# Start-up and phase-boundary rework: input DMAs and constants moved, first routing pass reordered on every engine, idle matmuls added on the tensor engine

A Trainium2 kernel in raw Bass, reviewed for correctness before it was run.

## The reference

~~~python
import numpy as np
import jax
import jax.numpy as jnp
def _softmax(x, axis=-1):
    return jax.nn.softmax(x, axis=axis)
def _gelu(x):
    return jax.nn.gelu(x, approximate=True)
def _silu(x):
    return jax.nn.silu(x)
def _sigmoid(x):
    return jax.nn.sigmoid(x)
def _layernorm(x, axis=-1, eps=1e-05):
    m = jnp.mean(x, axis=axis, keepdims=True)
    v = jnp.var(x, axis=axis, keepdims=True)
    return (x - m) / jnp.sqrt(v + eps)
def _scatter_add(tgt, idx, src, axis=0):
    return tgt.at[idx].add(src)
def _segment_sum(src, seg, n):
    return jax.ops.segment_sum(src, seg, n)
kernel_name = 'mk_macaron_d1_jaxref_r8_bac1ad'
def setup_inputs(seed: int=0):
    np.random.seed(seed)
    _w = jnp.asarray
    def _L0_attn_setup():
        import jax, jax.numpy as jnp
        import numpy as np
        N_HEADS = 16
        EPS = 1e-06
        key = jax.random.key(seed)
        ks = jax.random.split(key, 10)
        B, T, D = (2, 256, 128)
        x = jax.random.normal(ks[0], (B, T, D), dtype=jnp.float32)
        norm_w = jnp.ones((D,), dtype=jnp.float32)
        bound = float(np.sqrt(6.0 / (D + D)))
        def lin(k):
            return jax.random.uniform(k, (D, D), dtype=jnp.float32, minval=-bound, maxval=bound)
        Wq, Wk, Wv, Wo = (lin(ks[1]), lin(ks[2]), lin(ks[3]), lin(ks[4]))
        bq = jnp.zeros((D,), dtype=jnp.float32)
        bk = jnp.zeros((D,), dtype=jnp.float32)
        bv = jnp.zeros((D,), dtype=jnp.float32)
        bo = jnp.zeros((D,), dtype=jnp.float32)
        return {'x': x, 'norm_w': norm_w, 'Wq': Wq, 'bq': bq, 'Wk': Wk, 'bk': bk, 'Wv': Wv, 'bv': bv, 'Wo': Wo, 'bo': bo}
    _L0_attn_in = _L0_attn_setup()
    def _L0_ffn_setup():
        import jax, jax.numpy as jnp
        import numpy as np
        D_MODEL = 128
        MLP_DIM = 512
        N_EXPERTS = 8
        B, T = (4, 128)
        key = jax.random.key(seed)
        ks = jax.random.split(key, 7)
        scale_in = (1.0 / D_MODEL) ** 0.5
        scale_out = (1.0 / MLP_DIM) ** 0.5
        bound_g = (1.0 / D_MODEL) ** 0.5
        w_gate = jax.random.uniform(ks[0], (D_MODEL, N_EXPERTS), minval=-bound_g, maxval=bound_g, dtype=jnp.float32)
        b_gate = jax.random.uniform(ks[1], (N_EXPERTS,), minval=-bound_g, maxval=bound_g, dtype=jnp.float32)
        W1 = jax.random.uniform(ks[2], (N_EXPERTS, D_MODEL, MLP_DIM), minval=-scale_in, maxval=scale_in, dtype=jnp.float32)
        b1 = jnp.zeros((N_EXPERTS, MLP_DIM), dtype=jnp.float32)
        W2 = jax.random.uniform(ks[3], (N_EXPERTS, MLP_DIM, D_MODEL), minval=-scale_out, maxval=scale_out, dtype=jnp.float32)
        b2 = jnp.zeros((N_EXPERTS, D_MODEL), dtype=jnp.float32)
        x = jax.random.normal(ks[4], (B, T, D_MODEL), dtype=jnp.float32)
        return {'x': x, 'w_gate': w_gate, 'b_gate': b_gate, 'W1': W1, 'b1': b1, 'W2': W2, 'b2': b2}
    _L0_ffn_in = _L0_ffn_setup()
    _d = {'L0_attn_x': _L0_attn_in['x'], 'L0_attn_norm_w': _L0_attn_in['norm_w'], 'L0_attn_Wq': _L0_attn_in['Wq'], 'L0_attn_bq': _L0_attn_in['bq'], 'L0_attn_Wk': _L0_attn_in['Wk'], 'L0_attn_bk': _L0_attn_in['bk'], 'L0_attn_Wv': _L0_attn_in['Wv'], 'L0_attn_bv': _L0_attn_in['bv'], 'L0_attn_Wo': _L0_attn_in['Wo'], 'L0_attn_bo': _L0_attn_in['bo'], 'L0_ffn_w_gate': _L0_ffn_in['w_gate'], 'L0_ffn_b_gate': _L0_ffn_in['b_gate'], 'L0_ffn_W1': _L0_ffn_in['W1'], 'L0_ffn_b1': _L0_ffn_in['b1'], 'L0_ffn_W2': _L0_ffn_in['W2'], 'L0_ffn_b2': _L0_ffn_in['b2']}
    _x0 = _d['L0_attn_x']
    _d['L0_attn_x'] = jax.random.normal(jax.random.fold_in(jax.random.key(seed), 1), (8, 256, 128), dtype=_x0.dtype)
    del _x0
    return _d
def reference(L0_attn_x, L0_attn_norm_w, L0_attn_Wq, L0_attn_bq, L0_attn_Wk, L0_attn_bk, L0_attn_Wv, L0_attn_bv, L0_attn_Wo, L0_attn_bo, L0_ffn_w_gate, L0_ffn_b_gate, L0_ffn_W1, L0_ffn_b1, L0_ffn_W2, L0_ffn_b2):
    def _L0_attn_ref(x, norm_w, Wq, bq, Wk, bk, Wv, bv, Wo, bo):
        import jax, jax.numpy as jnp
        import numpy as np
        N_HEADS = 16
        EPS = 1e-06
        B, T, D = x.shape
        H = N_HEADS
        hd = D // H
        xn = x * jax.lax.rsqrt(jnp.mean(x * x, axis=-1, keepdims=True) + EPS) * norm_w
        q = (xn @ Wq.T + bq).reshape(B, T, H, hd).transpose(0, 2, 1, 3)
        k = (xn @ Wk.T + bk).reshape(B, T, H, hd).transpose(0, 2, 1, 3)
        v = (xn @ Wv.T + bv).reshape(B, T, H, hd).transpose(0, 2, 1, 3)
        scale = 1.0 / jnp.sqrt(jnp.asarray(hd, dtype=x.dtype))
        scores = jnp.einsum('bhqd,bhkd->bhqk', q, k) * scale
        causal = jnp.triu(jnp.ones((T, T), dtype=bool), k=1)
        scores = jnp.where(causal, jnp.asarray(-jnp.inf, dtype=scores.dtype), scores)
        attn = jax.nn.softmax(scores, axis=-1)
        out = jnp.einsum('bhqk,bhkd->bhqd', attn, v)
        out = out.transpose(0, 2, 1, 3).reshape(B, T, D)
        out = out @ Wo.T + bo
        return xn + out
    def _L0_ffn_ref(x, w_gate, b_gate, W1, b1, W2, b2):
        import jax, jax.numpy as jnp
        import numpy as np
        D_MODEL = 128
        MLP_DIM = 512
        N_EXPERTS = 8
        B, T = (4, 128)
        b, t, d = x.shape
        x_flat = x.reshape(b * t, d)
        logits = x_flat @ w_gate + b_gate
        probs = jax.nn.softmax(logits, axis=-1)
        route_p = jnp.max(probs, axis=-1)
        route_idx = jnp.argmax(probs, axis=-1)
        h = jnp.einsum('nd,edm->enm', x_flat, W1) + b1[:, None, :]
        h = jax.nn.relu(h)
        y = jnp.einsum('enm,emd->end', h, W2) + b2[:, None, :]
        n = b * t
        out = y[route_idx, jnp.arange(n)] * route_p[:, None]
        return out.reshape(b, t, d)
    x = L0_attn_x
    x = x + 0.5 * _L0_ffn_ref(_layernorm(x, axis=-1), L0_ffn_w_gate, L0_ffn_b_gate, L0_ffn_W1, L0_ffn_b1, L0_ffn_W2, L0_ffn_b2)
    x = x + _L0_attn_ref(_layernorm(x, axis=-1), L0_attn_norm_w, L0_attn_Wq, L0_attn_bq, L0_attn_Wk, L0_attn_bk, L0_attn_Wv, L0_attn_bv, L0_attn_Wo, L0_attn_bo)
    x = x + 0.5 * _L0_ffn_ref(_layernorm(x, axis=-1), L0_ffn_w_gate, L0_ffn_b_gate, L0_ffn_W1, L0_ffn_b1, L0_ffn_W2, L0_ffn_b2)
    return x
_drawn_inputs = setup_inputs
def setup_inputs(seed=0):
    import zlib
    import numpy as np
    out = dict(_drawn_inputs(seed))
    spreads = {'L0_attn_norm_w': (1.0, 0.2),
     'L0_attn_bq': (0.0, 0.8),
     'L0_attn_bk': (0.0, 0.8),
     'L0_attn_bv': (0.0, 0.1),
     'L0_attn_bo': (0.0, 0.1),
     'L0_ffn_b1': (0.0, 0.8),
     'L0_ffn_b2': (0.0, 0.424)}
    factors = {'L0_ffn_b_gate': 6.653}
    for name, (base, spread) in spreads.items():
        noise = np.random.default_rng([zlib.crc32(name.encode()), seed]).standard_normal(out[name].shape)
        drawn = base * np.exp(spread * noise) if base else spread * noise
        out[name] = jnp.asarray(drawn.astype(out[name].dtype))
    for name, factor in factors.items():
        out[name] = (out[name] * factor).astype(out[name].dtype)
    return out
~~~

## The kernel before

This version passed the check below.

Parts that the change does not touch are left out, as marked.

~~~python
from contextlib import ExitStack
import numpy as np
import concourse.bass as bass
from concourse import mybir
F32 = mybir.dt.float32
BF16 = mybir.dt.bfloat16
I32 = mybir.dt.int32
U32 = mybir.dt.uint32
ALU = mybir.AluOpType
ACT = mybir.ActivationFunctionType
AX = mybir.AxisListType
P = 128
D = 128
B, T = 8, 256
NT = B * T // P
NQ = NT // 4
NE, HID = 8, 512
HC = HID // P
NS = NT + NE - 1
WCOLS = HID + HC + D
ECOLS = WCOLS + HC * D
SPL = 3
RING = 12
OUT = 6
WRING = 3
NTOK = NT * P
CAP = NTOK + P
RW = 2 * D + 2
ID, PR = 2 * D, 2 * D + 1
REGIONS = NE * CAP
GATE = ([(0, 4, 0, 2, 0), (4, 8, 1, 3, 0), (8, 12, 0, 4, 0), (12, 16, 1, 4, 4 * NE)],
        [(0, 4, 0, 0, 0), (4, 8, 1, 0, 4 * NE), (8, 12, 0, 0, 0), (12, 14, 2, 4, 0), (14, 16, 3, 2, 0)])
CHUNK = ([(0, 4, 1, 2, 6), (4, 8, 2, 3, 7), (8, 16, 4, 4, 6)],
         [(0, 8, 2, 0, 1), (8, 12, 3, 0, 1), (12, 14, 4, 4, 5), (14, 16, 5, 2, 4)])
CNT_BANK = (2, 3)
LATE_UNITS = [(0, 4), (4, 8), (8, 12), (12, 14), (14, 16)]
NH, HD = 16, 8
NPAIR = NH // 2
BLK = 6
JROWS = BLK * HD
SROWS = 2 * JROWS
MROW = SROWS
KROWS = MROW + 3
NEG1_PAIR = -1082081408
LN_EPS, RMS_EPS = 1e-5, 1e-6
NEG = -1e30
SCALE = 1.0 / float(np.sqrt(np.float32(HD)))
C_ID, C_UP, C_MS, C_ONE, C_J, C_REV, C_BASE, C_PADR = 0, 128, 256, 384, 512, 528, 536, 544
C_T = C_PADR + NE
C_ROW = C_T + NS
C_IDS = C_ROW + NS
C_PAD = C_IDS + NT
C_END = C_PAD + 1
def constants():
    c = np.zeros((P, C_END), np.float32)
    i = np.arange(P)
    c[:, C_ID:C_ID + P] = np.eye(P)
    c[:, C_UP:C_UP + P] = i[:, None] < i[None, :]
    c[:, C_MS:C_MS + P] = np.where(i[None, :] > i[:, None], NEG, 0)
    c[:, C_ONE:C_ONE + P] = 1
    c[:, C_J:C_J + NT] = P * np.arange(NT) + REGIONS
    c[:, C_REV:C_REV + NE] = NE - np.arange(NE)
    c[:, C_BASE:C_BASE + NE] = CAP * np.arange(NE) + 1
    c[:, C_PADR:C_PADR + NE] = CAP * np.arange(NE) + 1 - REGIONS
    c[:, C_T:C_T + NS] = np.arange(NS)
    c[:, C_ROW:C_ROW + NS] = P * np.arange(NS) + 1
    c[:, C_IDS:C_IDS + NT] = P * np.arange(NT) + i[:, None]
    c[:, C_PAD] = NTOK + i
    return c
def build(nc, x_in, wqkvo, cols_in, rows_in, w_gate, experts_in, const_in, out):
    ctx = ExitStack()
    with ctx:
        def sb(name, shape, dt=F32):
            return ctx.enter_context(nc.sbuf_tensor(name, shape, dt))
        def sem(name):
            return ctx.enter_context(nc.semaphore(name))
        def sems(name, n):
            return [sem(f"{name}{i}") for i in range(n)]
        bank = [ctx.enter_context(nc.psum_tensor(f"bank{i}", [P, 512], F32)) for i in range(8)]
        row = sb("row", [P, NT, RW])
        xn = row[:, :, 0:D]
        x = row[:, :, D:2 * D]
        pad = sb("pad", [P, RW])
        cst = sb("cst", [P, C_END])
        cb = sb("cb", [P, C_J], BF16)
        wt = sb("wt", [P, 4, D])
        cols = sb("cols", [P, 3])
        rows = sb("rows", [P, 4 * D])
        experts = sb("experts", [P, NE, ECOLS])
        wg = sb("wg", [D, NE])
        ident = cst[:, C_ID:C_ID + P]
        ident_b = cb[:, C_ID:C_ID + P]
        norm_w, bv, bo = (rows[:, i * D:(i + 1) * D] for i in range(3))
        b_gate = sb("b_gate", [P, NE])[:, :]
        mhalf = sb("mhalf", [P, 4])
        st6 = sb("st6", [P, NT, 6])
        mv = sb("mv", [P, NT, 2])
        vs = sb("vs", [P, NT])
        nb = sb("nb", [P, NT])
        rs = sb("rs", [P, NT])
        gT = sb("gT", [P, 2, 512])
        lg = sb("lg", [P, NT, NE])
        sh = sb("sh", [P, NT, NE])
        ex = sb("ex", [P, NT, NE])
        mx = sb("mx", [P, NT])
        den = sb("den", [P, NT])
        oh = sb("oh", [P, NT, NE])
# ... lines 108 to 115 left out
        slotf = sb("slotf", [P, NT])
        slot = sb("slot", [P, NT], U32)
        gtj = sb("gtj", [P, NE, NT])
        ntl = sb("ntl", [P, NE])
# ... lines 120 to 156 left out
        disp_d = [nc.dram_tensor(f"disp_d{f}", [REGIONS + 1, RW], F32, kind="Internal").ap() for f in range(2)]
        x_d = nc.dram_tensor("x_d", [NTOK, D], F32, kind="Internal").ap()
        sp_d = nc.dram_tensor("sp_d", [B * 2 * BLK * P, T], BF16, kind="Internal").ap()
# ... lines 160 to 243 left out
        def loaded(engine, ap, top):
# ... lines 245 to 247 left out
            return values
        def scattered(f, k, n):
            return 16 * (f * len(range(k, NS, OUT)) + n)
        def units(n):
            return LATE_UNITS if n == 2 else [(4 * q, 4 * q + 4) for q in range(NQ)]
        MM_BANK = dict(skip_group_check=True)
        block = ctx.enter_context(nc.Block())
        t_rows = BLK * P
        @block.sync
        def _(sp):
            xv = x_in.rearrange("(t p) d -> p t d", p=P)
            for q in range(NQ):
                sp.dma_start(x[:, 4 * q:4 * q + 4, :], xv[:, 4 * q:4 * q + 4, :]).then_inc(x_in_s[q], 16)
            sp.dma_start(rows[:, :], rows_in.partition_broadcast(P)).then_inc(attw_s, 16)
            sp.dma_start(wt[:, :, :], wqkvo).then_inc(attw_s, 16)
            sp.dma_start(cols[:, :], cols_in).then_inc(attw_s, 16)
            for e in range(NE):
                sp.dma_start(experts[:, e, :], experts_in[e * P:(e + 1) * P, :]).then_inc(e_all, 16)
            def tok_view(dram, q):
                return dram[4 * q * P:4 * (q + 1) * P, :].rearrange("(t p) d -> p t d", p=P)
            def pad_rows(f, experts_):
                sp.wait_ge(pad_s, 2)
                sp.wait_ge(r_pad[f], 1)
                for e, r in zip(experts_, loaded(mybir.EngineType.SP, padi[0:1, experts_.start:experts_.stop],
                                                 REGIONS + 1 - P)):
                    sp.dma_start(disp_d[f][bass.ds(r, P), :], pad[:, :]).then_inc(d_pad[f], 16)
            def tile_loads(f):
                sp.wait_ge(r_row[f], 1)
                rows_ = loaded(mybir.EngineType.SP, rowi[0:1, 0:4], REGIONS + 1 - P)
                sp.wait_ge(d_tok[f], 16 * NT)
                sp.wait_ge(d_pad[f], 16 * NE)
                for t in range(NS):
                    if t >= RING:
                        sp.wait_ge(e_st[(t - RING) % OUT], scattered(f, (t - RING) % OUT, (t - RING) // OUT + 1))
                    sp.dma_start(xs_sb[:, t % RING, :], disp_d[f][bass.ds(rows_[t % 4], P), :]
                                 ).then_inc(e_xs[t % RING], 16)
                    if t % 4 == 3:
                        rows_ = loaded(mybir.EngineType.SP, rowi[0:1, t + 1:min(t + 5, NS)], REGIONS + 1 - P)
            def all_scattered(f):
                for k in range(OUT):
                    sp.wait_ge(e_st[k], scattered(f, k, len(range(k, NS, OUT))))
            def split_stores(*seqs):
                for b in seqs:
                    q = b // 2
                    sp.wait_ge(q_spl, q + 1)
                    toks = slice(b % 2 * T, (b % 2 + 1) * T)
                    for t, first, last in ((0, spl[:, q % SPL, 0:1, 0, toks].broadcast_to((P, 3, T)),
                                            spl[:, q % SPL, 1:4, 0, toks]),
                                           (1, spl[:, q % SPL, 1:4, 1, toks], spl[:, q % SPL, 0:3, 1, toks])):
                        dst = sp_d[(2 * b + t) * t_rows:(2 * b + t + 1) * t_rows, :].rearrange(
                            "(c r) n -> r c n", c=BLK)
                        sp.dma_start(dst[:, 0:3, :], first).then_inc(q_std[q], 16)
                        sp.dma_start(dst[:, 3:6, :], last).then_inc(q_std[q], 16)
            def stack_load(b, k, half):
                r0 = b * (2 * t_rows) if isinstance(b, int) else sp.snap(b * (2 * t_rows))
                need(sp, a_st, 12 * (b - 2) + 6 * half + 6)
                for j in range(2):
                    rows_j = slice(JROWS * j, JROWS * (j + 1))
                    for t, buf in ((0, qz[k][rows_j, half, j, :, :]),
                                   (1, ks[k][rows_j, 4 * half:4 * half + 4, :])):
                        src = sp_d[bass.ds(r0 + t * t_rows, t_rows), :].rearrange("(c g r) n -> c g (r n)", c=BLK, g=4)
                        sp.dma_start(buf, src[:, 2 * half + j, :]).then_inc(a_stk[k][half], 16)
            def max_rows(b, k, half):
                sp.wait_ge(a_mtc, 2 * b + half + 1)
                sp.dma_start(qz[k][MROW:MROW + 3, half, :, :, :].rearrange("s j i n -> s (j i n)"), mT[:, half, :]
                             ).then_inc(a_m[half], 16)
            tile_loads(0)
            all_scattered(0)
            for q in range(NQ):
                sp.dma_start(x[:, 4 * q:4 * q + 4, :], tok_view(x_d, q)).then_inc(x_ld[q], 16)
            sp.wait_ge(static_s, 6)
            split_stores(0, 1)
            sp.wait_ge(q_std[0], 128)
            for half in range(2):
                stack_load(0, 0, half)
# ... lines 323 to 334 left out
            split_stores(4, 5)
            sp.wait_ge(q_std[1], 128)
            for half in range(2):
                step(0, 0, half, 2, stores=(6 + half,))
            for q in range(2, NQ):
                sp.wait_ge(q_std[q], 128)
            with sp.Fori(0, 2) as i:
                for half in range(2):
                    step(2 * i + 1, 1, half, 2)
                for half in range(2):
                    step(2 * i + 2, 0, half, 2)
            for b, more in ((5, 2), (6, 1), (7, 0)):
                for half in range(2):
                    step(b, b % 2, half, more)
            pad_rows(1, range(0, NE // 2))
            tile_loads(1)
            all_scattered(1)
        @block.gpsimd
        def _(pool):
            pool.memset(mhalf[:, :], -0.5).then_inc(zero_s, 1)
            pool.memset(zero[:, :], 0.0).then_inc(zero_s, 1)
            pool.memset(pad[:, :], 0.0).then_inc(pad_s, 1)
            def stack_fill(k):
                pool.memset(qz[k][:, :, :, :, :].rearrange("p h j i n -> p (h j i n)").bitcast(F32), 0.0
                            ).then_inc(static_s, 1)
                pool.memset(ks[k][:, :, :].rearrange("p g n -> p (g n)").bitcast(I32), NEG1_PAIR
                            ).then_inc(static_s, 1)
            def ln_scale(n, q):
                t0, t1 = units(n)[q]
                ts = slice(t0, t1)
                mul, add = (1.0 + RMS_EPS, RMS_EPS * LN_EPS) if n == 1 else (1.0, LN_EPS)
                pool.wait_ge(ln_mv[n], q + 1)
                pool.tensor_scalar(vs[:, ts], mv[:, ts, 1], mul, add, ALU.mult, ALU.add).then_inc(ln_vs[n], 1)
                pool.wait_ge(ln_vs[n], q + 1)
                pool.tensor_tensor(rs[:, ts], vs[:, ts], mhalf[:, 0:t1 - t0], ALU.pow
                                   ).then_inc(ln_rs[n], 1)
            def dispatch(f, c, tiles):
                pool.wait_ge(r_pr[f], c + 1)
                pool.wait_ge(r_slot[f], c + 1)
                for t in tiles:
                    pool.indirect_dma_start(disp_d[f][:, :], bass.IndirectOffsetOnAxis(ap=slot[:, t:t + 1], axis=0),
                                            row[:, t, :], None).then_inc(d_tok[f], 16)
            def expert_tiles(f):
                target = out if f else x_d
                for t in range(NS):
                    pool.wait_ge(e_yc[f], t + 1)
                    pool.indirect_dma_start(
                        target[:, :],
                        bass.IndirectOffsetOnAxis(ap=xs_sb[:, t % RING, ID:ID + 1].bitcast(U32), axis=0),
                        ys_sb[:, t % OUT, :], None, bounds_check=NTOK - 1, oob_is_err=False
                        ).then_inc(e_st[t % OUT], 16)
            stack_fill(0)
            pool.wait_ge(zero_s, 2)
            for q in range(NQ):
                ln_scale(0, q)
            pool.wait_ge(ids_s, 1)
            for c, (t0, t1, _, _, _) in enumerate(CHUNK[0]):
                dispatch(0, c, range(t0, t1))
            stack_fill(1)
            pool.memset(va[:, :, :, :, :], 0.0).then_inc(static_s, 1)
            pool.wait_ge(static_s, 5)
            pool.memset(va[:, :, :, :, HD:HD + 1], 1.0).then_inc(static_s, 1)
            expert_tiles(0)
            def residual(q):
                tiles = slice(4 * q, 4 * q + 4)
                bc = lambda row: row.unsqueeze(1).broadcast_to((P, 4, D))
                pool.wait_ge(ln_xn[1], q + 1)
                pool.wait_ge(ln_xa[1], q + 1)
                if q > 0:
                    pool.wait_ge(q_res, 3 * q)
                pool.tensor_tensor(res[:, :, :], xn[:, tiles, :], bc(norm_w), ALU.mult).then_inc(q_res, 1)
                pool.wait_ge(q_res, 3 * q + 1)
                pool.tensor_tensor(res[:, :, :], res[:, :, :], bc(bo), ALU.add).then_inc(q_res, 1)
                pool.wait_ge(q_res, 3 * q + 2)
                pool.tensor_tensor(x[:, tiles, :], x[:, tiles, :], res[:, :, :], ALU.add).then_inc(q_res, 1)
            ln_scale(1, 0)
            for q in range(1, NQ):
                ln_scale(1, q)
                residual(q - 1)
            residual(NQ - 1)
            def max_split(b, half):
                n = 2 * b + half
                pool.wait_ge(a_mx, 6 * n + 6)
                need(pool, a_mt, n - 1)
                z_ = zero[:, 0:16].rearrange("p (q h) -> p q h", q=2)
                m_ = mh[:, half, :, :, :].rearrange("p q j h -> p q (j h)")
                r_, s_ = mr[:, half, :, :], mb[:, half, :, :, :]
# ... lines 422 to 430 left out
            def mask(b, half, pp, late):
# ... lines 432 to 440 left out
                pool.affine_select(out=p_, in_=p_, pattern=[[0, 4], [1, P]], compare_op=ALU.is_ge, fill=0.0,
                                   base=0, channel_multiplier=-1).then_inc(a_pm, 1)
            def step(b, half, more=True):
                if half == 0:
                    max_split(b, 1)
# ... lines 446 to 474 left out
        def _(act):
            def ln_apply(n, q, tiles=None):
                act.wait_ge(ln_nb[n], q + 1)
                t0, t1 = units(n)[q]
# ... lines 479 to 481 left out
                if not tiles or t == t1 - 1:
                    i1.then_inc(ln_xa[n], 1)
            def gate_copy(f, g):
                t0, t1, tb, _, _ = GATE[f][g]
                act.wait_ge(g_T[f], g + 1)
                if g >= 2:
                    act.wait_ge(g_lg[f], g - 1)
                act.copy(gT[:, g % 2, 0:(t1 - t0) * P], bank[tb][:, 0:(t1 - t0) * P]).then_inc(g_Tc[f], 1)
            def route_exp(f, c):
                t0, t1 = CHUNK[f][c][0:2]
                act.wait_ge(r_sh[f], c + 1)
                act.activation(ex[:, t0:t1, :], sh[:, t0:t1, :], ACT.Exp).then_inc(r_ex[f], 1)
            def pad_rows(f, experts_):
                act.wait_ge(pad_s, 2)
                act.wait_ge(r_pad[f], 1)
                for e0 in range(experts_.start, experts_.stop, 4):
                    for r in loaded(mybir.EngineType.Activation, padi[0:1, e0:e0 + 4], REGIONS + 1 - P):
                        act.dma_start(disp_d[f][bass.ds(r, P), :], pad[:, :]).then_inc(d_pad[f], 16)
            def expert_tiles(f):
                def copy_T(t, par):
# ... lines 502 to 504 left out
                def relu(t, par, k):
# ... lines 506 to 509 left out
                                            bias=ew[:, k, HID + c:HID + c + 1])
                    mm.then_inc(e_ha[f], 1)
                def step(t, k, do_T=True, do_h=True):
                    if do_T:
                        copy_T(t + 2, k % 2)
                    if do_h:
                        relu(t + 1, (k + 1) % 2, (k + 1) % WRING)
                copy_T(0, 0)
                copy_T(1, 1)
                relu(0, 0, 0)
                for t in range(NS):
                    step(t, t, do_T=t + 2 < NS, do_h=t + 1 < NS)
            act.dma_start(wg[:, :], w_gate).then_inc(gate_s, 16)
            act.dma_start(b_gate[:, :], rows_in[3 * D:3 * D + NE].partition_broadcast(P)).then_inc(gate_s, 16)
            act.dma_start(cst[:, :], const_in).then_inc(cst_s, 16)
            ln_apply(0, 0)
            gate_copy(0, 0)
            act.wait_ge(cst_s, 16)
            act.copy(cb[:, :], cst[:, 0:C_J]).then_inc(cb_s, 1)
            ln_apply(0, 1)
            gate_copy(0, 1)
            route_exp(0, 0)
            ln_apply(0, 2)
            ln_apply(0, 3)
            gate_copy(0, 2)
            gate_copy(0, 3)
            route_exp(0, 1)
            route_exp(0, 2)
            pad_rows(0, range(NE))
            expert_tiles(0)
            act.wait_ge(attw_s, 48)
            def quad_copy(q):
                act.wait_ge(q_T, q + 1)
                need(act, q_v, q - 1)
                act.copy(xnT[:, q % 2, :], bank[q % 2][:, :]).then_inc(q_Tc, 1)
            def quad_split1(q):
                act.wait_ge(q_qk, q + 1)
                if q >= SPL:
                    act.wait_ge(q_std[q - SPL], 128)
                for t in range(2):
                    mm = act.activation(spl[:, q % SPL, 0, t, :], bank[2 + 2 * (q % 2) + t][:, :], ACT.Identity,
                                        bias=cols[:, t:t + 1])
                mm.then_inc(q_s1, 1)
            def quad_split2(q):
                act.wait_ge(q_r, q + 1)
                act.copy(spl[:, q % SPL, 1, :, :], qkr[:, q % 2, :, :]).then_inc(q_s2, 1)
            ln_apply(1, 0)
            for q in range(NQ):
                quad_copy(q)
                if q > 0:
                    quad_split2(q - 1)
                quad_split1(q)
                if q + 1 < NQ:
                    ln_apply(1, q + 1)
            quad_split2(NQ - 1)
            def exp_unit(b, half, u):
                n = 12 * b + 6 * half + u
# ... lines 567 to 603 left out
            LATE_APPLY = [(1, 0), (1, 1), (1, 4), (1, 5)]
# ... lines 605 to 625 left out
        def _(dve):
            def ln_stats(n, q):
                t0, t1 = units(n)[q]
                if n == 0:
# ... lines 630 to 640 left out
                i1.then_inc(ln_mv[n], 1)
            def ln_bias(n, q):
                t0, t1 = units(n)[q]
                ts = slice(t0, t1)
                dve.wait_ge(ln_rs[n], q + 1)
                dve.scalar_tensor_tensor(nb[:, ts], mv[:, ts, 0], -1.0, rs[:, ts], ALU.mult, ALU.mult
                                         ).then_inc(ln_nb[n], 1)
            def ln_apply(n, q):
                t0, t1 = units(n)[q]
                dve.wait_ge(ln_rs[n], q + 1)
# ... lines 651 to 654 left out
                i1.then_inc(ln_xn[n], 1)
            def gate_copy(f, g):
                t0, t1, tb, _, _ = GATE[f][g]
                dve.wait_ge(g_T[f], g + 1)
# ... lines 659 to 666 left out
            def route_pick(f, c):
# ... lines 668 to 673 left out
                mxb = mx[:, ts].unsqueeze(2).broadcast_to((P, n, NE))
                dve.tensor_tensor(sh[:, ts, :], lg[:, ts, :], mxb, ALU.subtract).then_inc(r_sh[f], 1)
                chain(f, dve.tensor_tensor(oh[:, ts, :], lg[:, ts, :], mxb, ALU.is_equal))
                chain(f, dve.tensor_tensor(pick[:, ts, :], oh[:, ts, :],
# ... lines 678 to 693 left out
            def route_prob(f, c):
# ... lines 695 to 697 left out
                chain(f, dve.reciprocal(mx[:, ts], den[:, ts]))
                dve.tensor_scalar(row[:, ts, PR], mx[:, ts], 0.5, None, ALU.mult).then_inc(r_pr[f], 1)
            def route_slot(f, c):
                t0, t1, _, _, rb = CHUNK[f][c]
# ... lines 702 to 709 left out
                dve.scalar_tensor_tensor(slot[:, ts], best[:, ts], -float(CAP), slotf[:, ts], ALU.mult, ALU.add
                                         ).then_inc(r_slot[f], 1)
            def pad_table(f):
                dve.wait_ge(r_cnt[f], 1)
                dve.tensor_tensor(padi[:, :], bank[CNT_BANK[f]][:, 0:NE], cst[:, C_PADR:C_PADR + NE], ALU.add
# ... lines 715 to 735 left out
            def expert_tiles(f):
# ... lines 737 to 754 left out
                def scale(t):
                    dve.wait_ge(e_yb[f], t + 1)
                    need(dve, e_st[t % OUT], scattered(f, t % OUT, t // OUT))
                    k = t % RING
                    dve.scalar_tensor_tensor(ys_sb[:, t % OUT, :], yb[:, t % 2, :], xs_sb[:, k, PR:PR + 1],
                                             xs_sb[:, k, D:2 * D], ALU.mult, ALU.add).then_inc(e_yc[f], 1)
                dve.wait_ge(r_te[f], 1)
# ... lines 762 to 774 left out
                            te_ = loaded(mybir.EngineType.DVE, te[0:1, t + WRING:min(t + WRING + 4, NS)], NE - 1)
                        weights(t + WRING, t % WRING)
                    if t >= NS - 2:
                        scale(t)
            dve.memset(ones8[:, :], 1.0).then_inc(mask_s, 1)
            dve.memset(cum[:, 0, :], REGIONS / P).then_inc(mask_s, 1)
            for n in (2, 4, 8):
                dve.memset(keep[n][:, :, :], 1.0).then_inc(mask_s, 1)
            dve.wait_ge(mask_s, 5)
            for n in (2, 4, 8):
                dve.memset(keep[n][:, :, 0:1], 0.0).then_inc(mask_s, 1)
            ln_stats(0, 0)
            ln_bias(0, 0)
            ln_apply(0, 0)
            ln_stats(0, 1)
            ln_stats(0, 2)
            ln_bias(0, 1)
            ln_apply(0, 1)
            ln_stats(0, 3)
            dve.wait_ge(cst_s, 16)
            dve.tensor_copy(row[:, :, ID].bitcast(U32), cst[:, C_IDS:C_IDS + NT]).then_inc(ids_s, 1)
            dve.wait_ge(pad_s, 1)
            dve.tensor_copy(pad[:, ID:ID + 1].bitcast(U32), cst[:, C_PAD:C_PAD + 1]).then_inc(pad_s, 1)
            dve.wait_ge(gate_s, 32)
            route_pick(0, 0)
            route_prob(0, 0)
            route_slot(0, 0)
            ln_bias(0, 2)
            ln_apply(0, 2)
            ln_bias(0, 3)
            ln_apply(0, 3)
            route_pick(0, 1)
            route_prob(0, 1)
            route_slot(0, 1)
            route_pick(0, 2)
            route_prob(0, 2)
            pad_table(0)
            route_slot(0, 2)
            tile_table(0)
            dve.wait_ge(attw_s, 48)
            dve.tensor_scalar(wt[:, 0:3, :], wt[:, 0:3, :], cols[:, 2:3], None, ALU.mult).then_inc(w_nw, 1)
            expert_tiles(0)
            def quad_rest(q):
                par = q % 2
                dve.wait_ge(q_v, q + 1)
                dve.tensor_tensor(v[:, 4 * q:4 * q + 4, :], bank[6 + par][:, :].rearrange("p (t d) -> p t d", t=4),
                                  bv.unsqueeze(1).broadcast_to((P, 4, D)), ALU.add).then_inc(q_vc, 1)
                dve.wait_ge(q_s1, q + 1)
                need(dve, q_spl, q - 1)
                for t in range(2):
                    i1 = dve.scalar_tensor_tensor(qkr[:, par, t, :], bank[2 + 2 * par + t][:, :], cols[:, t:t + 1],
                                                  spl[:, q % SPL, 0, t, :], ALU.add, ALU.subtract)
# ... lines 827 to 834 left out
            def max_unit(b, half, u):
# ... lines 836 to 843 left out
                else:
                    dve.tensor_reduce(mh[:, half, 0, :, 2 * pp:2 * pp + 2].rearrange("p j i -> p i j"),
                                      bank[u % 2][:, :].rearrange("p (h n) -> p h n", h=4), AX.X, ALU.max
                                      ).then_inc(a_mx, 1)
            for q in range(NQ + 2):
                if q < NQ:
                    ln_stats(1, q)
                if q >= 3:
                    quad_split3(q - 3)
# ... lines 853 to 864 left out
            def normalise(b, qt):
                dve.wait_ge(a_oT, 2 * b + qt + 1)
                o = bank[7 - qt][:, :].rearrange("p (g j c) -> p g j c", g=NPAIR, j=2)
                dve.reciprocal(rl[:, qt, :, :], o[:, :, :, HD]).then_inc(a_rl, 1)
                dve.wait_ge(a_rl, 2 * b + qt + 1)
                dve.tensor_tensor(an[:, qt, :].rearrange("p (j g d) -> p g j d", j=2, g=NPAIR), o[:, :, :, 0:HD],
# ... lines 871 to 877 left out
            def step(b, k, half, more, first=False):
                for u in range(6):
# ... lines 880 to 890 left out
                    if isinstance(b, int) and b in (5, 6):
# ... lines 892 to 902 left out
                        if (half, u) == (0, 5):
                            ln_bias(2, b - 5)
            dve.wait_ge(static_s, 6)
            dve.wait_ge(q_vc, NQ)
            for u in range(2, 6):
                max_unit(0, 0, u)
# ... lines 909 to 911 left out
            for half in range(2):
                step(0, 0, half, True, first=True)
            dve.wait_ge(q_res, 3 * NQ)
            with dve.Fori(0, 2) as i:
                for k in range(2):
# ... lines 917 to 931 left out
            late_stats(2)
            gate_copy(1, 0)
            gate_copy(1, 1)
            ln_bias(2, 2)
            ln_apply(2, 2)
            route_pick(1, 0)
            normalise(6, 0)
# ... lines 939 to 945 left out
            route_slot(1, 1)
            ln_bias(2, 3)
            ln_apply(2, 3)
            normalise(7, 0)
            normalise(7, 1)
# ... lines 951 to 953 left out
            route_prob(1, 2)
            route_slot(1, 2)
            ln_bias(2, 4)
            ln_apply(2, 4)
            route_pick(1, 3)
            route_prob(1, 3)
            pad_table(1)
            route_slot(1, 3)
            tile_table(1)
            expert_tiles(1)
        @block.tensor
        def _(pe):
            pe.wait_ge(cst_s, 16)
            def gate_turn(f, g):
                t0, t1, tb, _, _ = GATE[f][g]
                if f == 0:
                    pe.wait_ge(ln_xn[0], g + 1)
                    pe.wait_ge(ln_xa[0], g + 1)
                    need(pe, g_Tc[0], g - 1)
                else:
                    if g < 2:
                        pe.wait_ge(ln_xa[2], g + 1)
                    else:
                        pe.wait_ge(ln_xn[2], g - 1)
                    if g == 4:
# ... lines 979 to 983 left out
                mm.then_inc(g_T[f], 1)
            def logits(f, g):
                t0, t1, _, lb, col = GATE[f][g]
                pe.wait_ge(g_Tc[f], g + 1)
                for t in range(t0, t1):
                    c0 = col + (t - t0) * NE
                    mm = pe.matmul(bank[lb][:, c0:c0 + NE], gT[:, g % 2, (t - t0) * P:(t - t0 + 1) * P], wg[:, :],
                                   start=True, stop=True)
                mm.then_inc(g_lg[f], 1)
            def ranks(f, c):
# ... lines 994 to 999 left out
                if c == 2 and f == 0:
                    pe.wait_ge(r_sm[0], 1)
                pe.matmul(bank[rb][:, 0:NE], cb[:, C_ONE:C_ONE + P], cum[:, c, :], start=True, stop=False)
                pe.wait_ge(r_oh[f], c + 1)
                pe.matmul(bank[rb][:, 0:NE], cb[:, C_UP:C_UP + P], sum_e[:, c, :], start=False, stop=True
# ... lines 1005 to 1010 left out
            def expert_tiles(f):
                def turn(t):
                    k = t % RING
                    pe.wait_ge(e_xs[k], 16 * (f * len(range(k, NS, RING)) + t // RING + 1))
                    need(pe, e_Tc[f], t - 1)
                    pe.transpose(bank[k % 2][:, 0:P], xs_sb[:, k, 0:D], ident).then_inc(e_T[f], 1)
                def hidden(t, i, k):
# ... lines 1018 to 1021 left out
                    for c in range(HC):
                        mm = pe.matmul(bank[2 + 2 * (k % 2) + c // 2][:, (c % 2) * P:(c % 2 + 1) * P],
                                       ew[:, k % WRING, c * P:(c + 1) * P], xsT[:, k % 2, :], start=True, stop=True)
                    mm.then_inc(e_h[f], 1)
                def output(t, k):
# ... lines 1027 to 1035 left out
                turn(0)
                turn(1)
                hidden(0, 0, 0)
                te_ = loaded(mybir.EngineType.PE, te[0:1, 0:4], NE - 1)
                for t in range(NS):
                    if t + 2 < NS:
                        turn(t + 2)
                    if t + 1 < NS:
                        hidden(t + 1, 0, t + 1)
                    output(t, t)
                    if t % 4 == 3:
                        te_ = loaded(mybir.EngineType.PE, te[0:1, t + 1:min(t + 5, NS)], NE - 1)
            gate_turn(0, 0)
            pe.wait_ge(gate_s, 32)
            logits(0, 0)
            gate_turn(0, 1)
            pe.wait_ge(cb_s, 1)
            ranks(0, 0)
            logits(0, 1)
            gate_turn(0, 2)
            gate_turn(0, 3)
            logits(0, 2)
            ranks(0, 1)
            logits(0, 3)
            ranks(0, 2)
            counts(0)
            expert_tiles(0)
            pe.wait_ge(w_nw, 1)
            def quad_turn(q):
                pe.wait_ge(ln_xn[1], q + 1)
                pe.wait_ge(ln_xa[1], q + 1)
                need(pe, q_Tc, q - 1)
                for t in range(4):
                    mm = pe.transpose(bank[q % 2][:, t * P:(t + 1) * P], xn[:, 4 * q + t, :], ident)
                mm.then_inc(q_T, 1)
            def quad_qk(q):
                pe.wait_ge(q_Tc, q + 1)
                need(pe, q_r, q - 1)
                for t in range(2):
                    mm = pe.matmul(bank[2 + 2 * (q % 2) + t][:, :], wt[:, t, :], xnT[:, q % 2, :],
                                   start=True, stop=True)
                mm.then_inc(q_qk, 1)
            def quad_v(q):
                need(pe, q_vc, q - 1)
                for t in range(4):
                    mm = pe.matmul(bank[6 + q % 2][:, t * D:(t + 1) * D], xnT[:, q % 2, t * P:(t + 1) * P],
                                   wt[:, 2, :], start=True, stop=True)
                mm.then_inc(q_v, 1)
            quad_turn(0)
            for q in range(NQ):
                quad_qk(q)
                quad_v(q)
                if q + 1 < NQ:
                    quad_turn(q + 1)
            maskS = cb[:, C_MS:C_MS + P]
# ... lines 1091 to 1227 left out
            for half in range(2):
                for u in range(6):
                    scores_q(0, 0, 0, half, u)
                    if half == 1 and u == 1:
                        pe.wait_ge(q_r, NQ)
                        pe.wait_ge(q_vc, NQ)
                        turn_max(0, 0)
            pe.wait_ge(a_mtc, 1)
            for half in range(2):
                step(0, 0, 0, half, True, first=True)
            with pe.Fori(0, 2) as i:
                for half in range(2):
                    step(2 * i + 1, i + 1, 1, half, True)
                for half in range(2):
                    step(2 * i + 2, i + 1, 0, half, True)
            for half in range(2):
                step(5, 3, 1, half, True)
            for half in range(2):
                step(6, 3, 0, half, True)
            for half in range(2):
                step(7, 3, 1, half, False)
            pv(7, 1, 1, 1)
            pe.wait_ge(a_x, 7)
            turn_out(7, 0)
            pe.wait_ge(a_e, 12 * B)
            gate_turn(1, 3)
            turn_out(7, 1)
            logits(1, 3)
            turn_norm(7)
            project(7)
            ranks(1, 2)
            gate_turn(1, 4)
            logits(1, 4)
            ranks(1, 3)
            counts(1)
            expert_tiles(1)
_INS = ["x", "wqkvo", "cols", "rows", "w_gate", "experts", "const"]
def kernel(L0_attn_x, L0_attn_norm_w, L0_attn_Wq, L0_attn_bq, L0_attn_Wk, L0_attn_bk, L0_attn_Wv, L0_attn_bv,
           L0_attn_Wo, L0_attn_bo, L0_ffn_w_gate, L0_ffn_b_gate, L0_ffn_W1, L0_ffn_b1, L0_ffn_W2, L0_ffn_b2):
    import concourse.bacc as bacc
    from concourse.bass_utils import run_bass_kernel_spmd
    f = lambda a: np.asarray(a)
    perm = np.arange(D).reshape(2, 2, NPAIR // 2, HD).transpose(1, 0, 3, 2).reshape(-1)
    wq, wk, wv, wo = (f(w).T for w in (L0_attn_Wq, L0_attn_Wk, L0_attn_Wv, L0_attn_Wo))
    pad = np.zeros(D - NE, f(L0_ffn_b_gate).dtype)
    w2 = f(L0_ffn_W2).reshape(NE, HC, P, D).transpose(0, 2, 1, 3).reshape(NE, P, HC * D)
    b2 = np.broadcast_to(f(L0_ffn_b2)[:, None, :], (NE, P, D))
    b1 = f(L0_ffn_b1).reshape(NE, HC, P).transpose(0, 2, 1)
    arrays = {
        "x": f(L0_attn_x).reshape(B * T, D),
        "wqkvo": np.stack([wq[:, perm], wk[:, perm], wv, wo], axis=1),
        "cols": np.stack([f(L0_attn_bq)[perm], f(L0_attn_bk)[perm], f(L0_attn_norm_w)], axis=1),
        "rows": np.concatenate([f(L0_attn_norm_w), f(L0_attn_bv), f(L0_attn_bo), f(L0_ffn_b_gate), pad]),
        "w_gate": f(L0_ffn_w_gate),
        "experts": np.concatenate([f(L0_ffn_W1), b1, b2, w2], axis=2).reshape(NE * P, ECOLS),
        "const": constants(),
# ... lines 1284 to 1286 left out
    args = [nc.dram_tensor(n, a.shape, mybir.dt.from_np(a.dtype), kind="ExternalInput").ap()
            for n, a in arrays.items()]
    out = nc.dram_tensor("out_0", (B * T, D), F32, kind="ExternalOutput").ap()
# ... lines 1290 to 1293 left out
~~~

## The change

The change shortens the start of the kernel and keeps the tensor engine's clock up across its idle gaps. The -0.5 exponents move into the constant table, the gate bias becomes a slice of `rows`, and all early loads are issued from the sync queue with `cst` right after the first slice of `x`. The first layer norm and routing pass is re-pipelined on the Pool, Scalar, Vector and Tensor engines, with the attention buffer fills placed in Pool's waiting time. Runs of matmuls on a zero tile (`warm`) are placed at the start and before each of three later phases, each held back by a semaphore so that it runs just before the real work.

~~~diff
--- before.py
+++ after.py
@@ -45,9 +45,10 @@
 LN_EPS, RMS_EPS = 1e-5, 1e-6
 NEG = -1e30
 SCALE = 1.0 / float(np.sqrt(np.float32(HD)))
 C_ID, C_UP, C_MS, C_ONE, C_J, C_REV, C_BASE, C_PADR = 0, 128, 256, 384, 512, 528, 536, 544
-C_T = C_PADR + NE
+C_MHALF = C_PADR + NE
+C_T = C_MHALF + 4
 C_ROW = C_T + NS
 C_IDS = C_ROW + NS
 C_PAD = C_IDS + NT
 C_END = C_PAD + 1
@@ -61,8 +62,9 @@
     c[:, C_J:C_J + NT] = P * np.arange(NT) + REGIONS
     c[:, C_REV:C_REV + NE] = NE - np.arange(NE)
     c[:, C_BASE:C_BASE + NE] = CAP * np.arange(NE) + 1
     c[:, C_PADR:C_PADR + NE] = CAP * np.arange(NE) + 1 - REGIONS
+    c[:, C_MHALF:C_MHALF + 4] = -0.5
     c[:, C_T:C_T + NS] = np.arange(NS)
     c[:, C_ROW:C_ROW + NS] = P * np.arange(NS) + 1
     c[:, C_IDS:C_IDS + NT] = P * np.arange(NT) + i[:, None]
     c[:, C_PAD] = NTOK + i
@@ -90,10 +92,9 @@
         wg = sb("wg", [D, NE])
         ident = cst[:, C_ID:C_ID + P]
         ident_b = cb[:, C_ID:C_ID + P]
         norm_w, bv, bo = (rows[:, i * D:(i + 1) * D] for i in range(3))
-        b_gate = sb("b_gate", [P, NE])[:, :]
-        mhalf = sb("mhalf", [P, 4])
+        b_gate = rows[:, 3 * D:3 * D + NE]
         st6 = sb("st6", [P, NT, 6])
         mv = sb("mv", [P, NT, 2])
         vs = sb("vs", [P, NT])
         nb = sb("nb", [P, NT])
@@ -257,9 +258,12 @@
         def _(sp):
             xv = x_in.rearrange("(t p) d -> p t d", p=P)
             for q in range(NQ):
                 sp.dma_start(x[:, 4 * q:4 * q + 4, :], xv[:, 4 * q:4 * q + 4, :]).then_inc(x_in_s[q], 16)
-            sp.dma_start(rows[:, :], rows_in.partition_broadcast(P)).then_inc(attw_s, 16)
+                if q == 0:
+                    sp.dma_start(cst[:, :], const_in).then_inc(cst_s, 16)
+            sp.dma_start(wg[:, :], w_gate).then_inc(gate_s, 16)
+            sp.dma_start(rows[:, :], rows_in.partition_broadcast(P)).then_inc(gate_s, 16)
             sp.dma_start(wt[:, :, :], wqkvo).then_inc(attw_s, 16)
             sp.dma_start(cols[:, :], cols_in).then_inc(attw_s, 16)
             for e in range(NE):
                 sp.dma_start(experts[:, e, :], experts_in[e * P:(e + 1) * P, :]).then_inc(e_all, 16)
@@ -350,9 +354,8 @@
             tile_loads(1)
             all_scattered(1)
         @block.gpsimd
         def _(pool):
-            pool.memset(mhalf[:, :], -0.5).then_inc(zero_s, 1)
             pool.memset(zero[:, :], 0.0).then_inc(zero_s, 1)
             pool.memset(pad[:, :], 0.0).then_inc(pad_s, 1)
             def stack_fill(k):
                 pool.memset(qz[k][:, :, :, :, :].rearrange("p h j i n -> p (h j i n)").bitcast(F32), 0.0
@@ -365,9 +368,9 @@
                 mul, add = (1.0 + RMS_EPS, RMS_EPS * LN_EPS) if n == 1 else (1.0, LN_EPS)
                 pool.wait_ge(ln_mv[n], q + 1)
                 pool.tensor_scalar(vs[:, ts], mv[:, ts, 1], mul, add, ALU.mult, ALU.add).then_inc(ln_vs[n], 1)
                 pool.wait_ge(ln_vs[n], q + 1)
-                pool.tensor_tensor(rs[:, ts], vs[:, ts], mhalf[:, 0:t1 - t0], ALU.pow
+                pool.tensor_tensor(rs[:, ts], vs[:, ts], cst[:, C_MHALF:C_MHALF + t1 - t0], ALU.pow
                                    ).then_inc(ln_rs[n], 1)
             def dispatch(f, c, tiles):
                 pool.wait_ge(r_pr[f], c + 1)
                 pool.wait_ge(r_slot[f], c + 1)
@@ -383,18 +386,20 @@
                         bass.IndirectOffsetOnAxis(ap=xs_sb[:, t % RING, ID:ID + 1].bitcast(U32), axis=0),
                         ys_sb[:, t % OUT, :], None, bounds_check=NTOK - 1, oob_is_err=False
                         ).then_inc(e_st[t % OUT], 16)
             stack_fill(0)
-            pool.wait_ge(zero_s, 2)
-            for q in range(NQ):
-                ln_scale(0, q)
+            pool.wait_ge(cst_s, 16)
+            ln_scale(0, 0)
+            ln_scale(0, 1)
+            stack_fill(1)
+            ln_scale(0, 2)
+            ln_scale(0, 3)
+            pool.memset(va[:, :, :, :, :], 0.0).then_inc(static_s, 1)
+            pool.wait_ge(static_s, 5)
+            pool.memset(va[:, :, :, :, HD:HD + 1], 1.0).then_inc(static_s, 1)
             pool.wait_ge(ids_s, 1)
             for c, (t0, t1, _, _, _) in enumerate(CHUNK[0]):
                 dispatch(0, c, range(t0, t1))
-            stack_fill(1)
-            pool.memset(va[:, :, :, :, :], 0.0).then_inc(static_s, 1)
-            pool.wait_ge(static_s, 5)
-            pool.memset(va[:, :, :, :, HD:HD + 1], 1.0).then_inc(static_s, 1)
             expert_tiles(0)
             def residual(q):
                 tiles = slice(4 * q, 4 * q + 4)
                 bc = lambda row: row.unsqueeze(1).broadcast_to((P, 4, D))
@@ -518,27 +523,20 @@
                 copy_T(1, 1)
                 relu(0, 0, 0)
                 for t in range(NS):
                     step(t, t, do_T=t + 2 < NS, do_h=t + 1 < NS)
-            act.dma_start(wg[:, :], w_gate).then_inc(gate_s, 16)
-            act.dma_start(b_gate[:, :], rows_in[3 * D:3 * D + NE].partition_broadcast(P)).then_inc(gate_s, 16)
-            act.dma_start(cst[:, :], const_in).then_inc(cst_s, 16)
-            ln_apply(0, 0)
-            gate_copy(0, 0)
             act.wait_ge(cst_s, 16)
             act.copy(cb[:, :], cst[:, 0:C_J]).then_inc(cb_s, 1)
-            ln_apply(0, 1)
-            gate_copy(0, 1)
-            route_exp(0, 0)
-            ln_apply(0, 2)
-            ln_apply(0, 3)
-            gate_copy(0, 2)
-            gate_copy(0, 3)
+            for q in range(NQ):
+                ln_apply(0, q)
+                gate_copy(0, q)
+                if q == 2:
+                    route_exp(0, 0)
             route_exp(0, 1)
             route_exp(0, 2)
             pad_rows(0, range(NE))
             expert_tiles(0)
-            act.wait_ge(attw_s, 48)
+            act.wait_ge(attw_s, 32)
             def quad_copy(q):
                 act.wait_ge(q_T, q + 1)
                 need(act, q_v, q - 1)
                 act.copy(xnT[:, q % 2, :], bank[q % 2][:, :]).then_inc(q_Tc, 1)
@@ -783,36 +781,31 @@
             dve.wait_ge(mask_s, 5)
             for n in (2, 4, 8):
                 dve.memset(keep[n][:, :, 0:1], 0.0).then_inc(mask_s, 1)
             ln_stats(0, 0)
-            ln_bias(0, 0)
-            ln_apply(0, 0)
-            ln_stats(0, 1)
-            ln_stats(0, 2)
-            ln_bias(0, 1)
-            ln_apply(0, 1)
-            ln_stats(0, 3)
+            for q in range(1, NQ):
+                ln_stats(0, q)
+                ln_bias(0, q - 1)
+                ln_apply(0, q - 1)
+            ln_bias(0, NQ - 1)
+            ln_apply(0, NQ - 1)
             dve.wait_ge(cst_s, 16)
-            dve.tensor_copy(row[:, :, ID].bitcast(U32), cst[:, C_IDS:C_IDS + NT]).then_inc(ids_s, 1)
-            dve.wait_ge(pad_s, 1)
-            dve.tensor_copy(pad[:, ID:ID + 1].bitcast(U32), cst[:, C_PAD:C_PAD + 1]).then_inc(pad_s, 1)
             dve.wait_ge(gate_s, 32)
             route_pick(0, 0)
+            dve.tensor_copy(row[:, :, ID].bitcast(U32), cst[:, C_IDS:C_IDS + NT]).then_inc(ids_s, 1)
             route_prob(0, 0)
             route_slot(0, 0)
-            ln_bias(0, 2)
-            ln_apply(0, 2)
-            ln_bias(0, 3)
-            ln_apply(0, 3)
             route_pick(0, 1)
             route_prob(0, 1)
             route_slot(0, 1)
+            dve.wait_ge(pad_s, 1)
+            dve.tensor_copy(pad[:, ID:ID + 1].bitcast(U32), cst[:, C_PAD:C_PAD + 1]).then_inc(pad_s, 1)
             route_pick(0, 2)
+            pad_table(0)
             route_prob(0, 2)
-            pad_table(0)
             route_slot(0, 2)
             tile_table(0)
-            dve.wait_ge(attw_s, 48)
+            dve.wait_ge(attw_s, 32)
             dve.tensor_scalar(wt[:, 0:3, :], wt[:, 0:3, :], cols[:, 2:3], None, ALU.mult).then_inc(w_nw, 1)
             expert_tiles(0)
             def quad_rest(q):
                 par = q % 2
@@ -962,8 +955,13 @@
             tile_table(1)
             expert_tiles(1)
         @block.tensor
         def _(pe):
+            def warm(b, n):
+                for _ in range(n):
+                    pe.matmul(bank[b][:, 0:P], zero[:, :], zero[:, :], start=True, stop=True)
+            pe.wait_ge(zero_s, 1)
+            warm(7, 16)
             pe.wait_ge(cst_s, 16)
             def gate_turn(f, g):
                 t0, t1, tb, _, _ = GATE[f][g]
                 if f == 0:
@@ -1044,24 +1042,29 @@
                         hidden(t + 1, 0, t + 1)
                     output(t, t)
                     if t % 4 == 3:
                         te_ = loaded(mybir.EngineType.PE, te[0:1, t + 1:min(t + 5, NS)], NE - 1)
+            pe.wait_ge(cb_s, 1)
+            pe.wait_ge(gate_s, 32)
             gate_turn(0, 0)
-            pe.wait_ge(gate_s, 32)
+            gate_turn(0, 1)
             logits(0, 0)
-            gate_turn(0, 1)
-            pe.wait_ge(cb_s, 1)
+            gate_turn(0, 2)
+            logits(0, 1)
             ranks(0, 0)
-            logits(0, 1)
-            gate_turn(0, 2)
             gate_turn(0, 3)
             logits(0, 2)
             ranks(0, 1)
             logits(0, 3)
             ranks(0, 2)
             counts(0)
+            pe.wait_ge(d_tok[0], 16 * (NT - 2))
+            warm(0, 12)
             expert_tiles(0)
             pe.wait_ge(w_nw, 1)
+            for k in range(OUT):
+                pe.wait_ge(e_st[k], scattered(0, k, len(range(k, NS, OUT))))
+            warm(0, 14)
             def quad_turn(q):
                 pe.wait_ge(ln_xn[1], q + 1)
                 pe.wait_ge(ln_xa[1], q + 1)
                 need(pe, q_Tc, q - 1)
@@ -1259,8 +1262,10 @@
             gate_turn(1, 4)
             logits(1, 4)
             ranks(1, 3)
             counts(1)
+            pe.wait_ge(r_pr[1], 4)
+            warm(0, 22)
             expert_tiles(1)
 _INS = ["x", "wqkvo", "cols", "rows", "w_gate", "experts", "const"]
 def kernel(L0_attn_x, L0_attn_norm_w, L0_attn_Wq, L0_attn_bq, L0_attn_Wk, L0_attn_bk, L0_attn_Wv, L0_attn_bv,
            L0_attn_Wo, L0_attn_bo, L0_ffn_w_gate, L0_ffn_b_gate, L0_ffn_W1, L0_ffn_b1, L0_ffn_W2, L0_ffn_b2):
~~~

## The check

The check is the build for the chip, then a run in the instruction-level simulator with its race detector on. The run must end, and the outputs must be finite and agree with the reference within bounds. The ways it can end:

A. it passes
B. a data race: two accesses to the same memory (SBUF, PSUM or DRAM) that nothing orders, a PSUM bank conflict among them
C. a semaphore race: a wait that different increments can meet, or an increment or clear that is not ordered with a wait and can change what the wait sees
D. deadlock or hang: instructions wait on each other for ever, whether the build finds the cycle, the simulator stops, or the run times out
E. NaN or inf turns up in an output or on the way
F. wrong values: finite, but they differ from the reference by more than the check allows
G. a read of memory that was never written or still holds another tile's data, or an access out of bounds
H. the build refuses the kernel: no space, an operand or instruction that the hardware rules do not allow, or a check of the builder such as low-precision accumulation
I. the chip stops the program with an error

## The review, before the run

**Moved inputs.** `gate_s` now counts `wg` and `rows`, 16 + 16, and both waiters ask for 32. `attw_s` counts `wt` and `cols`, and both visible waits were lowered from 48 to 32. `bv` is read by Vector after its `gate_s` wait. Pool's `residual` reads `norm_w` and `bo` after `ln_xn[1]`, which Vector raises after that same wait. Safe.

**Constants.** `C_T = C_MHALF + 4` shifts every later column consistently. A unit has at most 4 tiles, so `cst[:, C_MHALF:C_MHALF + t1 - t0]` stays inside its field. Pool waits for `cst_s` 16 before the first `ln_scale`. `cb` still copies only `0:C_J`.

**zero_s.** One increment remains and the Tensor engine waits for 1. Pool lost its own wait, yet `max_split` reads `zero`. The order still holds: the Tensor engine waits on `zero_s` before anything else, and Pool later waits on results derived from it (`e_yc`, `a_mx`). `warm` needs `zero` to be 128 wide. The declaration is not shown, but the slice `zero[:, 0:16]` suggests a wider tile.

**First routing pass, deadlock.**
- `gate_turn(0, 2)` needs `g_Tc` 1. `gate_copy(0, 2)` needs `g_lg` 1, and `logits(0, 0)` precedes that turn.
- Scalar's `route_exp(0, 0)` needs `route_pick(0, 0)`. Besides input loads and Vector's own work, that needs only `g_lg` 1 and Vector's four applies, which depend on Pool alone.
- `ranks(0, 0)` blocks `gate_turn(0, 3)` until `r_oh` 1, which does not need the fourth turn.
- `pad_table(0)` before `route_prob(0, 2)` needs `counts(0)`, which follows `ranks(0, 2)` and `r_oh` 3 from `route_pick(0, 2)`.

No cycle is visible.

**Pool order.** `static_s` reaches 5 from Pool's own fills before the wait for 5, and 6 after it. `ids_s` still precedes `dispatch`, and `pad_s` still goes 1, then 2.

**Banks under `warm`.**
- Bank 7 is untouched at the start, and `ranks(0, 1)` is a later write by the same engine.
- For `warm(0, 12)`, the last reader of bank 0 is `gate_copy(0, 2)`, and `logits(0, 2)` waited for `g_Tc` 3.
- For `warm(0, 14)`, the waits on every `e_st[k]` at its full pass-0 count cover the expert copies.
- For `warm(0, 22)`, `r_pr[1]` reaches 4 over four chunks, after Vector read the logits in bank 0.

Each group is closed by `start=True, stop=True`, and its zeros are overwritten before anyone reads them.

**The wait that deserves least trust:** `pe.wait_ge(d_tok[0], 16 * (NT - 2))`. `NT` is 16, so the wait is for 224 out of 256. `dispatch` issues 16 indirect DMAs, each with `.then_inc(d_tok[f], 16)`. No DMA waits for an earlier one to complete. Chunk 2 alone issues tiles 8 to 15 back to back.

Even with the first eight finished (128), 224 can be met by any six of the last eight, or by partial counts from all eight. The Trainium skill's page "DMA: Bandwidth & Descriptors" says that DMAs complete out of order even from one issuing engine. It also says that a wait below the full sum does not tell which transfer landed.

The other visible DMA waits avoid this shape. `x_in_s[q]`, `x_ld[q]` and `q_std[q]` are separate per quad. `e_st[k]` and `e_xs[k]` are reused only after their previous transfer is known to be done. The sync engine waits for `d_tok[f]` at its full `16 * NT`. No data depends on the new wait, so values would be right. A detector that judges semaphore waits themselves would object, because the last increments are not ordered with the wait. It would pass only if one queue's DMAs are taken as completing in order.

**Numerics.** The arithmetic is unchanged.

Chances: A 0.29, B 0.05, C 0.55, D 0.04, E 0.01, F 0.01, G 0.01, H 0.03, I 0.01.

Forecast: C

## The result

The version failed with a semaphore race.

~~~text
SemaphoreRace: PE (I-4365) waits for semaphore $166 tokens_dispatched0 >= 224, which can be met by Pool (I-751) (incremented it to 16), Pool (I-754) (incremented it to 32), Pool (I-757) (incremented it to 48), Pool (I-760) (incremented it to 64), Pool (I-765) (incremented it to 80), Pool (I-768) (incremented it to 96), Pool (I-771) (incremented it to 112), Pool (I-774) (incremented it to 128), Pool (I-779) (incremented it to 144), Pool (I-782) (incremented it to 160), Pool (I-785) (incremented it to 176), Pool (I-788) (incremented it to 192), Pool (I-791) (incremented it to 208), Pool (I-794) (incremented it to 224) and also by Pool (I-757) (incremented it to 48), Pool (I-760) (incremented it to 64), Pool (I-765) (incremented it to 80), Pool (I-768) (incremented it to 96), Pool (I-771) (incremented it to 112), Pool (I-774) (incremented it to 128), Pool (I-779) (incremented it to 144), Pool (I-782) (incremented it to 160), Pool (I-785) (incremented it to 176), Pool (I-788) (incremented it to 192), Pool (I-791) (incremented it to 208), Pool (I-794) (incremented it to 224), Pool (I-797) (incremented it to 240), Pool (I-800) (incremented it to 256): on hardware the wait may pass after either.
~~~

## The repair

A later version passed the same check. Against the failing version:

~~~diff
--- before.py
+++ after.py
@@ -950,23 +950,26 @@
             ln_apply(2, 4)
             route_pick(1, 3)
             route_prob(1, 3)
             pad_table(1)
             route_slot(1, 3)
             tile_table(1)
             expert_tiles(1)
         @block.tensor
         def _(pe):
-            def warm(b, n):
+            def idle_work(b, n):
                 for _ in range(n):
                     pe.matmul(bank[b][:, 0:P], zero[:, :], zero[:, :], start=True, stop=True)
+            def all_dispatched(f):
+                pe.wait_ge(d_tok[f], 16 * NT)
+                pe.wait_ge(d_pad[f], 16 * NE)
             pe.wait_ge(zero_s, 1)
-            warm(7, 16)
+            idle_work(7, 20)
             pe.wait_ge(cst_s, 16)
             def gate_turn(f, g):
                 t0, t1, tb, _, _ = GATE[f][g]
                 if f == 0:
                     pe.wait_ge(ln_xn[0], g + 1)
                     pe.wait_ge(ln_xa[0], g + 1)
                     need(pe, g_Tc[0], g - 1)
                 else:
                     if g < 2:
@@ -1051,25 +1054,28 @@
             gate_turn(0, 2)
             logits(0, 1)
             ranks(0, 0)
             gate_turn(0, 3)
             logits(0, 2)
             ranks(0, 1)
             logits(0, 3)
             ranks(0, 2)
             counts(0)
-            pe.wait_ge(d_tok[0], 16 * (NT - 2))
-            warm(0, 12)
+            pe.wait_ge(r_row[0], 1)
+            idle_work(5, 36)
+            all_dispatched(0)
+            idle_work(5, 5)
             expert_tiles(0)
-            pe.wait_ge(w_nw, 1)
+            idle_work(5, 20)
             for k in range(OUT):
                 pe.wait_ge(e_st[k], scattered(0, k, len(range(k, NS, OUT))))
-            warm(0, 14)
+            idle_work(5, 16)
+            pe.wait_ge(w_nw, 1)
             def quad_turn(q):
                 pe.wait_ge(ln_xn[1], q + 1)
                 pe.wait_ge(ln_xa[1], q + 1)
                 need(pe, q_Tc, q - 1)
                 for t in range(4):
                     mm = pe.transpose(bank[q % 2][:, t * P:(t + 1) * P], xn[:, 4 * q + t, :], ident)
                 mm.then_inc(q_T, 1)
             def quad_qk(q):
                 pe.wait_ge(q_Tc, q + 1)
@@ -1253,24 +1259,27 @@
             pe.wait_ge(a_x, 7)
             turn_out(7, 0)
             pe.wait_ge(a_e, 12 * B)
             gate_turn(1, 3)
             turn_out(7, 1)
             logits(1, 3)
             turn_norm(7)
             project(7)
             ranks(1, 2)
+            idle_work(6, 5)
             gate_turn(1, 4)
             logits(1, 4)
+            idle_work(6, 2)
             ranks(1, 3)
             counts(1)
-            pe.wait_ge(r_pr[1], 4)
-            warm(0, 22)
+            idle_work(6, 20)
+            all_dispatched(1)
+            idle_work(6, 5)
             expert_tiles(1)
 _INS = ["x", "wqkvo", "cols", "rows", "w_gate", "experts", "const"]
 def kernel(L0_attn_x, L0_attn_norm_w, L0_attn_Wq, L0_attn_bq, L0_attn_Wk, L0_attn_bk, L0_attn_Wv, L0_attn_bv,
            L0_attn_Wo, L0_attn_bo, L0_ffn_w_gate, L0_ffn_b_gate, L0_ffn_W1, L0_ffn_b1, L0_ffn_W2, L0_ffn_b2):
     import concourse.bacc as bacc
     from concourse.bass_utils import run_bass_kernel_spmd
     f = lambda a: np.asarray(a)
     perm = np.arange(D).reshape(2, 2, NPAIR // 2, HD).transpose(1, 0, 3, 2).reshape(-1)
     wq, wk, wv, wo = (f(w).T for w in (L0_attn_Wq, L0_attn_Wk, L0_attn_Wv, L0_attn_Wo))
~~~

## Why

The failing line is the new wait on the tensor engine, between `counts(0)` and `warm(0, 12)`:

`pe.wait_ge(d_tok[0], 16 * (NT - 2))`

With `NT` = 16 it asks for 224. The increments come from Pool's `dispatch`, which issues one indirect DMA per tile with `.then_inc(d_tok[f], 16)`. The full sum is 16 × 16 = 256, so the wait is meant to pass with two tiles still outstanding. Nothing in the code says which two.

`dispatch` waits for `r_pr` and `r_slot` once per chunk and then issues its tiles. It never waits for an earlier scatter to complete. Starting order on Pool is therefore fixed, but completion order is not.

The tool's message shows this directly. `CHUNK[0]` gives chunks of 4, 4 and 8 tiles. The Pool instructions listed run I-751 to I-760, I-765 to I-774 and I-779 to I-800, which is 4, 4 and 8 instructions. Counted out, I-751 is tile 0 and I-800 is tile 15.

- The first set that meets the wait is I-751 to I-794, tiles 0 to 13: 14 × 16 = 224.
- The second set is I-757 to I-800, tiles 2 to 15: also 14 × 16 = 224.

So the wait may pass with tiles 14 and 15 missing, or with tiles 0 and 1 missing. The checker refuses a wait that different sets of increments can meet.

In the repair, `all_dispatched(0)` replaces this wait. It contains `pe.wait_ge(d_tok[f], 16 * NT)`, which asks for 256. Only all sixteen scatters together reach that sum, so there is one way to meet it. This is a cure of the wait and not a way round the checker. The sync engine's `tile_loads` already waited for the same full count in the version that passed.

The second line of `all_dispatched`, `pe.wait_ge(d_pad[f], 16 * NE)`, is a full count too. It was not needed for this fault. It holds the idle matmuls just before `expert_tiles` back until the pad rows have landed as well.

The rest of the repair has nothing to do with the message:

- `warm` is renamed `idle_work`, the matmul counts change, and further runs are added.
- The idle matmuls move from bank 0 to bank 5 in the first pass and to bank 6 in the second.
- `pe.wait_ge(w_nw, 1)` moves behind the `e_st` waits.
- `pe.wait_ge(r_row[0], 1)` is added, and `pe.wait_ge(r_pr[1], 4)` is replaced by `all_dispatched(1)`.

The smallest repair the evidence supports is to change `16 * (NT - 2)` to `16 * NT` and leave everything else alone. Deleting the wait would also remove this message, and `warm(0, 12)` takes no data from the scatters. Neither was run.

One thing stays open. The output shown is a single message, and the repair changed the banks and several waits together with the faulty line. Whether the failing version would have met a second fault behind this one, for instance over the idle matmuls in bank 0, is not shown.

## On a chip

In the lines shown, no value depends on this wait: the idle matmuls behind it read `zero` and write bank 0, and the real expert loads still wait for the full `16 * NT` on the sync engine. The skill page "DMA: Bandwidth & Descriptors" says that the engines a DMA runs on finish independently, so on a chip the wait could really pass with parts of several tiles missing, and the idle matmuls would start at an uncertain moment. That they do no further harm rests on reading the code; no chip run is shown.

## The review in hindsight

The review named the line, the mechanism and the letter. The deciding step was setting 224 against the 256 that sixteen scatters add, together with "No DMA waits for an earlier one to complete." From that it follows that the wait cannot tell which tiles landed.

It also compared this wait with the other visible DMA waits, which use full counts or one semaphore per transfer in flight. That marked it as the odd one out, and the review pointed to the sync engine's full `16 * NT`, the count the repair adopts.

Its worked example is right but narrower than the tool's: "Even with the first eight finished (128), 224 can be met by any six of the last eight" looks only inside the last chunk. The tool's second set leaves out tiles 0 and 1, so the ambiguity crosses chunk borders too. The chunk waits on `r_pr` and `r_slot` order only the issue of the scatters, and the review's sentence that no DMA waits for an earlier one already covers this. The forecast does not depend on it.

## What to carry to other kernels

When a change adds a wait on a semaphore that several DMAs raise, compare the threshold with the sum of all increments that can have been issued before the wait passes. A lower threshold that different transfers in flight can reach counts increments and does not tell which transfers have landed, even when one engine issued them all in order. This holds also for a wait that guards only timing, because the race detector judges the wait itself. Wait for the full count, or give each transfer in flight its own semaphore and wait for that transfer's full increment.
